# A change to a kernel

A Trainium2 kernel in raw Bass. Each change is traced through the code before it is run; then its result is given, and at the end why.

## The inputs

The reference program's inputs, by name, type and shape:

~~~text
L0_attn_x: float32 [4, 2048, 256]
L0_attn_norm_w: float32 [256]
L0_attn_norm_b: float32 [256]
L0_attn_in_proj_w: float32 [1024, 256]
L0_attn_conv_w_f: float32 [512, 1, 4]
L0_attn_conv_b_f: float32 [512]
L0_attn_x_proj_w_f: float32 [48, 512]
L0_attn_dt_proj_w_f: float32 [512, 16]
L0_attn_dt_proj_b_f: float32 [512]
L0_attn_A_log_f: float32 [512, 16]
L0_attn_D_f: float32 [512]
L0_attn_conv_w_r: float32 [512, 1, 4]
L0_attn_conv_b_r: float32 [512]
L0_attn_x_proj_w_r: float32 [48, 512]
L0_attn_dt_proj_w_r: float32 [512, 16]
L0_attn_dt_proj_b_r: float32 [512]
L0_attn_A_log_r: float32 [512, 16]
L0_attn_D_r: float32 [512]
L0_attn_out_proj_w: float32 [256, 512]
L0_ffn_attn_norm_w: float32 [256]
L0_ffn_ffn_norm_w: float32 [256]
L0_ffn_wq: float32 [256, 256]
L0_ffn_wk: float32 [64, 256]
L0_ffn_wv: float32 [64, 256]
L0_ffn_wo: float32 [256, 256]
L0_ffn_gate_w: float32 [8, 256]
L0_ffn_expert_w: float32 [8, 256, 256]
~~~

## The kernel

This version passes the check below. Parts that the changes do not touch are left out, as marked.

~~~python
import concourse.bass as bass
from concourse import mybir
from contextlib import ExitStack
F32 = mybir.dt.float32
BF16 = mybir.dt.bfloat16
F16 = mybir.dt.float16
ALU = mybir.AluOpType
ACT = mybir.ActivationFunctionType
AX = mybir.AxisListType
P = 128
C = 256
CK = C // P
CH = 512
TT = CH // P
HEADS, KVH, HD = 16, 4, 16
# ... lines 16 to 18 left out
DI, DS, DTR = 512, 16, 16
DM = DI // P
TAPS = 4
HALO = TAPS - 1
WIN = CH + 2 * HALO
UNITS = DM * DS
# ... lines 25 to 31 left out
    def sb(self, name, shape, dtype=F32):
        return self.ctx.enter_context(self.nc.sbuf_tensor(f"{self.tag}_{name}", shape, dtype))
    def sem(self, name):
        self.sems.append(self.nc.alloc_semaphore(f"{self.tag}_{name}"))
        return self.sems[-1]
# ... lines 37 to 47 left out
def hold(eng, sem, value, passed):
    eng.wait_ge(sem, value)
    eng.sem_inc(passed, 1)
def rows(ap, i):
    return ap[bass.ds(i * CH, CH), :].rearrange("(t p) c -> p t c", p=P)
def cols(ap, i):
    return ap[:, bass.ds(i * CH, CH)].rearrange("(m p) t -> p m t", p=P)
def make_constants(nc, psum, ident, spread, unscale, expand, w_norm, wqT, wkT, e_norm, expT, exp_high, exp_low):
    with Phase(nc, "const") as ph:
        sb, sem = ph.sb, ph.sem
# ... lines 58 to 61 left out
        most, root, both = sb("most", [P, 2]), sb("root", [P, 2]), sb("both", [P, 1])
# ... lines 63 to 67 left out
        made, w_in, squares, sums, largest, roots, small = (sem(n) for n in
# ... lines 69 to 158 left out
def ffn_in(nc, tag, psum, ident, spread, x, t_out, qp, kp, v_out, w_norm, wqT, wkT, wvT, B, S):
    NC = S // CH
    n_chunks = B * NC
    STORES = 16 * (1 + 2 * (CK + 1))
    with Phase(nc, tag) as ph:
        sb, sem = ph.sb, ph.sem
        xs = [sb(f"xs{p}", [P, TT, C]) for p in range(2)]
        tn = [sb(f"tn{p}", [P, TT, C]) for p in range(2)]
        an = sb("an", [P, TT, C])
# ... lines 168 to 182 left out
        dve_passed, sp_passed = sem("dve_passed"), sem("sp_passed")
# ... lines 184 to 187 left out
        stored = [sem("stored_even"), sem("stored_odd")]
# ... lines 189 to 352 left out
def attention(nc, tag, psum, ident, unscale, qp, kp, v_in, ao, B, S):
    NT_Q = S // P
    NQB = S // CH
    N = B * KVH
    NBUF = 3
# ... lines 358 to 368 left out
    LAG = 2
# ... lines 370 to 381 left out
    def back_close(s):
        back = s - LAG - 1
# ... lines 384 to 420 left out
    U = {}
# ... lines 422 to 430 left out
    place = {when: {use: n for n, use in enumerate(U[when])} for when in U}
# ... lines 432 to 441 left out
    with Phase(nc, tag) as ph:
        sb, sem = ph.sb, ph.sem
        Q = [sb(f"q{p}", [P, 2, REP // 2, HALF * P], F16) for p in range(NBUF)]
        K = [sb(f"k{p}", [P, S], F16) for p in range(NBUF)]
# ... lines 446 to 448 left out
        on = sb("on", [P, TT, REP, HD])
# ... lines 450 to 455 left out
        made, loaded = sem("made"), [sem(f"loaded{p}") for p in range(NBUF)]
        m_ps, m_red, n_max, mT_ps = sem("m_ps"), sem("m_red"), sem("n_max"), sem("mT_ps")
        m_high, m_low, m_in = sem("m_high"), sem("m_low"), sem("m_in")
        sp_passed, pool_passed, pe_passed = sem("sp_passed"), sem("pool_passed"), sem("pe_passed")
        s_ps, e_ready, masked, pv = sem("s_ps"), sem("e_ready"), sem("masked"), sem("pv")
        o_sb, oT_ps, recip, normed, stored = sem("o_sb"), sem("oT_ps"), sem("recip"), sem("normed"), sem("stored")
        BANK_O = 4
# ... lines 463 to 473 left out
        with nc.Block() as block:
# ... lines 475 to 546 left out
            def _(pe):
# ... lines 548 to 612 left out
                def step(it, par, when):
                    q, k = Q[par], K[par]
                    last = (par + 2) % NBUF
                    for s in range(NB):
# ... lines 617 to 632 left out
                        half = len(todo) // 4 * 2
# ... lines 634 to 755 left out
def ffn_out(nc, tag, psum, ident, expand, ao, t_in, x, x_out, w_norm, woT, gateT, exp_high, exp_low, n_chunks):
# ... lines 757 to 759 left out
    with Phase(nc, tag) as ph:
        sb, sem = ph.sb, ph.sem
# ... lines 762 to 785 left out
        w_in, we_in, ones, masks, sp_passed = sem("w_in"), sem("we_in"), sem("ones"), sem("masks"), sem("sp_passed")
# ... lines 787 to 793 left out
        stored = [sem("stored_even"), sem("stored_odd")]
        BANK_A, BANK_O, BANK_L, BANKS_E = 0, 2, 2, (4, 5, 6, 7)
# ... lines 796 to 802 left out
        with nc.Block() as block:
# ... lines 804 to 917 left out
            def _(act):
                act.wait_ge(w_in, 48)
                def first(i, par):
# ... lines 921 to 949 left out
            def _(dve):
# ... lines 951 to 1003 left out
                def add_experts(i, par, t, those):
                    if t == 0:
                        dve.wait_ge(comb_ready, i + 1)
                    for e in those:
# ... lines 1008 to 1012 left out
                        nc.vector.scalar_tensor_tensor(acc[:, e % 2, :], psum[:, BANKS_E[(n // 2) % 4], (e % 2) * C:(e % 2 + 1) * C],
                                                             comb[par][:, t, e:e + 1], so_far, ALU.mult, ALU.add).then_inc(added, 1)
                def finish(i, par, t):
                    dve.wait_ge(added, ADDED0 + TT * NE * i + (t + 1) * NE)
                    if t == 0:
                        dve.wait_ge(x_in[par], 16 * (i // 2 + 1))
                        dve.wait_ge(stored[par], 16 * (i // 2))
                    nc.vector.scalar_tensor_tensor(res[par][:, t, :], acc[:, (NE - 1) % 2, :], 0.5, xs[par][:, t, :],
                                                   ALU.mult, ALU.add).then_inc(r_ready, 1)
# ... lines 1022 to 1049 left out
def mamba_in(nc, tag, psum, ident, x, base, xp, zs, w_norm, b_norm, inT, B, S):
    NC = S // CH
    n_chunks = B * NC
    with Phase(nc, tag) as ph:
        sb, sem = ph.sb, ph.sem
        xs = [sb(f"xs{p}", [P, TT, C]) for p in range(2)]
        sn = sb("sn", [P, TT, C])
        an = sb("an", [P, TT, C])
# ... lines 1058 to 1075 left out
        dve_passed, sp_passed = sem("dve_passed"), sem("sp_passed")
# ... lines 1077 to 1085 left out
        X_BANKS, Z_BANKS = (2, 3), (4, 5)
# ... lines 1087 to 1094 left out
        with nc.Block() as block:
            @block.sync
            def _(sp):
                def load(i, par):
                    sp.dma_start(xs[par][:, :, :], rows(x, i)).then_inc(x_in[par], 16)
                def store_base(i, par):
                    sp.dma_start(rows(base, i), bs[par][:, :, :]).then_inc(b_stored[par], 16)
# ... lines 1102 to 1114 left out
                def step(i, par, nxt, more):
# ... lines 1116 to 1124 left out
                    sp.dma_start(cols(zs, i), zo[par][:, :, :]).then_inc(z_stored[par], 16)
# ... lines 1126 to 1133 left out
            def _(dve):
                nc.vector.memset(zero[:, :, :], 0.0).then_inc(zeroed, 1)
                nc.vector.memset(onesb[:, :], 1.0).then_inc(w_small, 1)
                def statistics(i, par):
# ... lines 1138 to 1144 left out
                    nc.vector.tensor_scalar(va[:, :], mv[:, :, 1], 1e-5, None, ALU.add).then_inc(small, 1)
# ... lines 1146 to 1150 left out
                    nc.vector.tensor_scalar(vc[:, :], vb[:, :], 1e-5, None, ALU.add).then_inc(small, 1)
# ... lines 1152 to 1163 left out
                def add_base(i, par):
                    dve.wait_ge(b_stored[par], 16 * (i // 2))
                    nc.vector.tensor_tensor(bs[par][:, :, :], xs[par][:, :, :], sn[:, :, :], ALU.add).then_inc(b_ready, 1)
                def weights():
# ... lines 1168 to 1170 left out
                    nc.vector.tensor_scalar(root_w[:, :], root_w[:, :], 1.0 / FULL, 1e-15, ALU.mult, ALU.add).then_inc(w_small, 1)
# ... lines 1172 to 1183 left out
                def copy_x(i, par, m):
# ... lines 1185 to 1187 left out
                    nc.vector.tensor_scalar(xo[par][:, m, :], psum[:, X_BANKS[m % 2], :], uw[:, 0:1], beta[:, m:m + 1],
                                            ALU.mult, ALU.add).then_inc(x_ready, 1)
# ... lines 1190 to 1220 left out
            def _(pe):
# ... lines 1222 to 1243 left out
                def project(i, par, half, m):
                    bank, made = ((X_BANKS, x_ps), (Z_BANKS, z_ps))[half]
                    pe.wait_ge((x_ready, z_ready)[half], READ0 + DM * i + m - 1)
# ... lines 1247 to 1251 left out
                    ins.then_inc(made, 1)
# ... lines 1253 to 1264 left out
            def _(act):
# ... lines 1266 to 1275 left out
                def parts(i, par):
                    act.wait_ge(aT_ps, i + 1)
                    act.wait_ge(a_low, i)
                    nc.scalar.activation(aT[:, :, :], psum[:, 0:CK, :], ACT.Copy, scale=UP).then_inc(aT_sb, 1)
                    if not (isinstance(i, int) and i < 2):
                        act.wait_ge(z_ps, DM * (i - 1))
                    nc.scalar.activation(ah[par][:, :, :], psum[:, 0:CK, :], ACT.Copy, scale=UP).then_inc(a_high, 1)
                act.wait_ge(w_in, 48)
                for k in range(CK):
                    nc.scalar.activation(sqb[:, k, :], wi[:, k, :], ACT.Square, scale=wn[:, k:k + 1]).then_inc(w_squares, 1)
# ... lines 1286 to 1289 left out
                for k in range(CK):
                    nc.scalar.activation(wh[:, k, :], wi[:, k, :], ACT.Copy, scale=sc[:, k:k + 1]).then_inc(w_high, 1)
# ... lines 1292 to 1299 left out
                    if more:
                        root(i + 2)
                phase_steps(act, step)
def mamba_scans(nc, tag, psum, ident, xp, y, both, weights, B, S):
    NC = S // CH
    N = B * NC
# ... lines 1306 to 1330 stand in the diff
        u = [sb(f"u{p}", [P, DM, CH]) for p in range(2)]
        dt = [sb(f"dt{p}", [P, DM, CH]) for p in range(2)]
        du = [sb(f"du{p}", [P, DM, CH]) for p in range(2)]
# ... lines 1334 to 1348 stand in the diff
        an = [sb(f"an{d}", [P, DM, DS]) for d in "fr"]
        wx = [sb(f"wx{d}", [P, DM, BC + DTR]) for d in "fr"]
        wt = [sb(f"wt{d}", [BC + DTR, DI]) for d in "fr"]
        bcd = [nc.dram_tensor(f"{tag}_bcd{p}", (BC, CH), F32, kind="Internal").ap() for p in range(2)]
        sp_passed, pool_passed, pe_passed = sem("sp_passed"), sem("pool_passed"), sem("pe_passed")
        cw_in, a_exp, a_neg, diags = (sem(n) for n in ("cw_in", "a_exp", "a_neg", "diags"))
        w_in = [sem("w_in_f"), sem("w_in_r")]
        cleared, win_in, cv_ps, cv_sb, u_ready = sem("cleared"), sem("win_in"), sem("cv_ps"), sem("cv_sb"), sem("u_ready")
        xp_ps, xd_sb, bT_ps, bT_sb = (sem(n) for n in ("xp_ps", "xd_sb", "bT_ps", "bT_sb"))
        bc_out, c_in, b_in = sem("bc_out"), [sem(f"c_in{n}") for n in range(NCS)], [sem("b_in_even"), sem("b_in_odd")]
        dt_ps, dt_read, logs, dt_ready, du_ready = sem("dt_ps"), sem("dt_read"), sem("logs"), sem("dt_ready"), sem("du_ready")
        exps, dt_added = sem("exps"), sem("dt_added")
# ... lines 1361 to 1366 stand in the diff
        def place(i, rev):
            return (8 * N - 1 - i) % N if rev else i % N
        def in_steps(eng, step):
            def alone(i):
                step(i, i % 2, i == 0, i % NC == 0, i % NC == NC - 1, lambda k: i + k >= N)
            def batches(first, count, rev):
                if count > 0:
                    with eng.Fori(0, count) as b:
                        for r in range(NC):
                            step(b * NC + first + r, r % 2, False, r == 0, r == NC - 1, lambda k: rev)
# ... lines 1377 to 1379 left out
            for i in range(max(N - NC, NC), N + NC):
                alone(i)
            batches(N + NC, B - 1, True)
        def chunk_of(i, par, n):
            return (i, par, n) if n < DS else (i + 1, 1 - par, n - DS)
        with nc.Block() as block:
            @block.sync
            def _(sp):
                def load(i, rev):
                    at = place(i, rev)
# ... lines 1390 to 1397 stand in the diff
                def row_c(i, par, n):
                    if n == 0:
                        hold(sp, bc_out, 16 * (i + 1), sp_passed)
                    sp.dma_start(cs[:, n % NCS, :], bcd[par][DS + n:DS + n + 1, :].to_broadcast([P, CH])).then_inc(c_in[n % NCS], 16)
                def row_b(i, par, j):
                    sp.dma_start(bs[(par * (NP % 2) + j) % 2][:, :], bcd[par][POOL_N[j]:POOL_N[j] + 1, :].to_broadcast([P, CH])
# ... lines 1404 to 1406 left out
                for d in range(2):
                    _, conv_b, xprojT, dtT, dt_b, a_log, d_w = weights[d]
                    for dst, src in ((cb[d][:, :], conv_b), (tb[d][:, :], dt_b), (dw[d][:, :], d_w), (an[d][:, :, :], a_log),
# ... lines 1410 to 1412 left out
                sp.wait_ge(cv_ps, DM)
                load(1, 1 >= N)
                store_bc(0, 0)
                for n in range(NCS):
                    row_c(0, 0, n)
                for j in range(2):
                    row_b(0, 0, j)
                def step(i, par, first, opens, ends, way):
                    for n in range(DS):
                        if n == 0:
                            hold(sp, cv_ps, DM * (i + 2), sp_passed)
# ... lines 1424 to 1437 stand in the diff
                            hold(sp, pool_b, b_count(i, n), sp_passed)
                            j = POOL_N.index(n) + 2
                            row_b(*((i, par, j) if j < NP else (i + 1, 1 - par, j - NP)))
                in_steps(sp, step)
                store(M - 1, True)
                sp.wait_ge(stored, 16 * M)
                sp.wait_ge(win_in, 16 * (M + 2))
                sp.wait_ge(bc_out, 16 * (M + 1))
                for n in range(NCS):
                    sp.wait_ge(c_in[n], 16 * (DS // NCS * M + 1))
                for p in range(2):
                    sp.wait_ge(b_in[p], 16 * len(range(p, NP * M + 2, 2)))
                sp.wait_ge(y_in, 16 * (N + 1))
            @block.gpsimd
            def _(pool):
                def softplus(i, par):
                    hold(pool, logs, DM * (i + 1), pool_passed)
                    nc.gpsimd.dma_start(dt[par][:, :, :], sp1[:, :, :], accum_op=ALU.add).then_inc(dt_added, 16)
                def times_u(i, par):
                    pool.wait_ge(dt_added, 16 * i)
                    pool.wait_ge(u_ready, i + 1)
                    nc.gpsimd.tensor_tensor(du[par][:, :, :], dt[par][:, :, :], u[par][:, :, :], ALU.mult).then_inc(du_ready, 1)
                def times_b(i, par, n):
                    turn, j = b_turn(par, n), POOL_N.index(n)
                    pool.wait_ge(b_in[turn], 16 * ((NP * i + j) // 2 + 1))
                    pool.wait_ge(du_ready, i + 1)
                    nc.gpsimd.tensor_tensor(dbp[:, :, :], du[par][:, :, :], bs[turn][:, :].unsqueeze(1).to_broadcast([P, DM, CH]),
                                            ALU.mult).then_inc(pool_b, 1)
                def step(i, par, first, opens, ends, way):
                    for n in range(DS):
                        pool.wait_ge(c_in[n % NCS], 16 * (DS // NCS * i + n // NCS + 1))
                        pool.wait_ge(carried, DS * i + n + 1)
                        nc.gpsimd.tensor_tensor(h[n % NH][:, :, :], h[n % NH][:, :, :],
                                                cs[:, n % NCS, :].unsqueeze(1).to_broadcast([P, DM, CH]), ALU.mult).then_inc(hc_ready, 1)
# ... lines 1472 to 1479 left out
            def _(pe):
                pe.wait_ge(w_in[0], 96)
                pe.wait_ge(diags, 2)
                def taps(m, js, bank, rev):
                    for j in js:
                        off = 2 * HALO - j if rev else j
# ... lines 1486 to 1502 stand in the diff
                    ins.then_inc(xp_ps, 1)
                def turn_b(i):
                    hold(pe, xd_sb, i + 1, pe_passed)
                    for t in range(TT):
                        ins = nc.tensor.transpose(psum[:, BANK_X, t * BC:(t + 1) * BC], xd[0:BC, t * P:(t + 1) * P], ident[0:BC, 0:BC])
                    ins.then_inc(bT_ps, 1)
                def dt_proj(i, m, rev, bank=BANK_X):
                    if m == 0:
                        pe.wait_ge(bT_sb, i + 1)
                    elif bank == BANK_X:
                        pe.wait_ge(dt_read, 2 * (DM * i + m))
                    nc.tensor.matmul(psum[:, bank, :], wt[rev][BC:BC + DTR, m * P:(m + 1) * P], xd[BC:BC + DTR, :],
                                     start=True, stop=True, tile_position=(BC, 0)).then_inc(dt_ps, 1)
                def row_b(i, par, n):
                    if n == 0:
                        pe.wait_ge(bT_sb, i + 1)
                    for t in range(TT):
                        ins = nc.tensor.transpose(psum[:, BANK_B, t * P:(t + 1) * P], bT[par][:, t, n:n + 1].to_broadcast([P, P]), ident[:, :])
                    ins.then_inc(b_ps, 1)
# ... lines 1522 to 1547 stand in the diff
                pe.wait_ge(win_in, 16)
                for m in range(DM):
                    taps(m, range(TAPS), m, False).then_inc(cv_ps, 1)
                x_proj(0, 0, False)
                turn_b(0)
                for m in range(DM):
                    dt_proj(0, m, False, m)
                row_b(0, 0, 0)
                pe.wait_ge(win_in, 32)
                for m in range(DM):
                    if m == DM - 1:
                        pe.wait_ge(dt_read, 2)
# ... lines 1560 to 1568 stand in the diff
                        if n == PE_TURN:
# ... lines 1570 to 1577 stand in the diff
                            add_other(i)
                        if n >= LAG:
# ... lines 1580 to 1588 stand in the diff
                act.wait_ge(w_in[0], 96)
                nc.scalar.activation(an[0][:, :, :], an[0][:, :, :], ACT.Exp).then_inc(a_exp, 1)
                def conv_out(i, par, m, rev):
                    act.wait_ge(cv_ps, DM * i + m + 1)
                    nc.scalar.activation(u[par][:, m, :], psum[:, BANK_X, :], ACT.Identity, bias=cb[rev][:, m:m + 1]).then_inc(cv_sb, 1)
                def silu(i, par):
                    act.wait_ge(cv_sb, DM * (i + 1))
                    nc.scalar.activation(u[par][:, :, :], u[par][:, :, :], ACT.Silu).then_inc(u_ready, 1)
                    nc.scalar.preload_act_table_set(EXP_LN)
                def split(i):
                    act.wait_ge(xp_ps, i + 1)
                    act.wait_ge(bc_out, 16 * i)
                    nc.scalar.activation(xd[:, :], psum[0:BC + DTR, BANK_X, :], ACT.Copy).then_inc(xd_sb, 1)
                def keep_b(i, par):
                    act.wait_ge(bT_ps, i + 1)
                    nc.scalar.activation(bT[par][:, :, :], psum[:, BANK_X, 0:TT * BC].rearrange("p (t n) -> p t n", n=BC), ACT.Copy
                                         ).then_inc(bT_sb, 1)
                def softplus_in(i, par, m, rev, bank=BANK_X):
                    act.wait_ge(dt_ps, DM * i + m + 1)
                    if m == 0 and isinstance(i, int) and i == 1:
# ... lines 1609 to 1614 stand in the diff
                    act.wait_ge(dt_read, 2 * (DM * i + m + 1))
                    nc.scalar.activation(sp1[:, m, :], sp1[:, m, :], ACT.Exp, scale=-1.0).then_inc(exps, 1)
                def softplus_ln(i, m):
                    act.wait_ge(exps, DM * i + m + 1)
                    nc.scalar.activation(sp1[:, m, :], sp1[:, m, :], ACT.Ln, bias=1.0).then_inc(logs, 1)
# ... lines 1620 to 1630 stand in the diff
                        nc.scalar.activation(u[i][:, m, :], psum[:, banks[m], :], ACT.Silu, bias=cb[0][:, m:m + 1]).then_inc(cv_sb, 1)
                    nc.scalar.preload_act_table_set(EXP_LN)
                    act.wait_ge(cv_sb, DM * (i + 1))
                    act.sem_inc(u_ready, 1)
                first_silu(0, range(DM))
                split(0)
                keep_b(0, 0)
                for m in range(DM):
                    softplus_in(0, 0, m, False, m)
                for m in range(DM):
                    softplus_exp(0, m)
                for m in range(DM):
                    softplus_ln(0, m)
# ... lines 1644 to 1649 stand in the diff
                    for k, (n, m) in enumerate(UNIT):
                        if k >= 2 or not first:
                            act.wait_ge(scanned, UNITS * i + k - 1)
                        if k == 0 and first:
                            act.wait_ge(dt_ready, 1)
                        elif k == 0:
                            act.wait_ge(dt_added, 16 * i)
# ... lines 1657 to 1666 stand in the diff
                            softplus_ln(i + 1, m)
                        if m != 1:
                            continue
                        if n == A_SPLIT:
                            split(i + 1)
                        if n == A_TURN:
# ... lines 1673 to 1687 stand in the diff
                nc.vector.memset(zeros[:, :], 0.0).then_inc(cleared, 1)
                def diagonals(d):
                    for m in range(DM):
                        for j in range(TAPS):
                            ins = nc.vector.tensor_scalar(cwd[d][:, m, j, :], ident[:, :], cw[d][:, m, j:j + 1], None, ALU.mult)
                    ins.then_inc(diags, 1)
                def skips(d):
                    for m in range(DM):
                        ins = nc.vector.tensor_scalar(dwd[d][:, m, :], ident[:, :], dw[d][:, m:m + 1], None, ALU.mult)
                    ins.then_inc(diags, 1)
                def negate(d):
                    dve.wait_ge(a_exp, d + 1)
                    nc.vector.tensor_scalar(an[d][:, :, :], an[d][:, :, :], -1.0, None, ALU.mult).then_inc(a_neg, 1)
# ... lines 1701 to 1709 left out
                def times_b(i, par, n):
                    dve.wait_ge(b_ps, b_count(i, n))
                    if n == 0:
                        dve.wait_ge(du_ready, i + 1)
                    nc.vector.tensor_tensor(db[b_turn(par, n)][:, :, :], du[par][:, :, :],
                                            psum[:, BANK_B, :].unsqueeze(1).to_broadcast([P, DM, CH]), ALU.mult).then_inc(dve_b, 1)
                dve.wait_ge(logs, DM)
                nc.vector.tensor_tensor(dt[0][:, :, :], sp1[:, :, :], dt[0][:, :, :], ALU.add).then_inc(dt_ready, 1)
                dve.wait_ge(dt_ready, 1)
                nc.vector.tensor_tensor(du[0][:, :, :], dt[0][:, :, :], u[0][:, :, :], ALU.mult).then_inc(du_ready, 1)
                times_b(0, 0, 0)
                negate(1)
# ... lines 1722 to 1728 stand in the diff
                            if not first:
                                dve.wait_ge(carried, DS * (i - 1) + n + 1)
                            if n == NH - 1 and not first:
                                dve.wait_ge(y_done, DM * i)
                            elif n >= NH:
# ... lines 1734 to 1745 stand in the diff
    n_chunks = B * NC
    STORES = 16 * (1 + 2 * (CK + 1))
    with Phase(nc, tag) as ph:
        sb, sem = ph.sb, ph.sem
        xs = [sb(f"xs{p}", [P, TT, C]) for p in range(2)]
        tn = [sb(f"tn{p}", [P, TT, C]) for p in range(2)]
        an = sb("an", [P, TT, C])
# ... lines 1753 to 1773 left out
        dve_passed, sp_passed = sem("dve_passed"), sem("sp_passed")
# ... lines 1775 to 1778 left out
        stored = [sem("stored_even"), sem("stored_odd")]
# ... lines 1780 to 1786 left out
        with nc.Block() as block:
            @block.sync
            def _(sp):
                def load(i, par):
                    sp.dma_start(ys[par][:, :, :], cols(y_in, i)).then_inc(y_loaded[par], 16)
                    sp.dma_start(zt[par][:, :, :], cols(z_in, i)).then_inc(y_loaded[par], 16)
                    sp.dma_start(bs[par][:, :, :], rows(base, i)).then_inc(loaded[par], 16)
                def store_x(i, par):
                    sp.dma_start(rows(x_out, i), xs[par][:, :, :]).then_inc(x_stored[par], 16)
                def store_t(i, par):
                    sp.dma_start(rows(t_out, i), tn[par][:, :, :]).then_inc(t_stored[par], 16)
# ... lines 1798 to 1811 left out
                def step(i, par, nxt, more):
                    b, token = i // NC, bass.ds((i % NC) * CH, CH)
                    def store_part(part):
                        for m in range(CK):
                            heads = bass.ds(b * HEADS + m * (P // HD), P // HD)
                            sp.dma_start(qp[heads, part, :, token], q2[par][:, part, m, :]).then_inc(stored[par], 16)
                        sp.dma_start(kp[bass.ds(b * KVH, KVH), part, :, token], k2[par][:, part, :]).then_inc(stored[par], 16)
# ... lines 1819 to 1828 left out
                    sp.dma_start(rows(v_out, i), vs[par][:, :, :]).then_inc(stored[par], 16)
# ... lines 1830 to 1832 left out
                for p in range(2):
                    sp.wait_ge(t_stored[p], 16 * (n_chunks // 2))
                    sp.wait_ge(stored[p], STORES * (n_chunks // 2))
# ... lines 1836 to 1851 left out
            def _(dve):
                def join(i, par):
                    dve.wait_ge(loaded[par], 16 * (i // 2 + 1))
                    dve.wait_ge(x_stored[par], 16 * (i // 2))
                    for n in range(2):
                        dve.wait_ge(o_ps, 2 * i + n + 1)
                        nc.vector.tensor_tensor(xs[par][:, 2 * n:2 * n + 2, :], psum[:, 6 + n, :].rearrange("p (t c) -> p t c", t=2),
                                                bs[par][:, 2 * n:2 * n + 2, :], ALU.add).then_inc(joined, 1)
                def statistics(i, par):
# ... lines 1861 to 1867 left out
                    nc.vector.tensor_scalar(va[:, :], mv[:, :, 1], 1e-5, None, ALU.add).then_inc(small, 1)
# ... lines 1869 to 1873 left out
                    nc.vector.tensor_scalar(vc[:, :], vb[:, :], 1e-6, None, ALU.add).then_inc(small, 1)
# ... lines 1875 to 1887 left out
                def split_low_q(i, par):
                    dve.wait_ge(stored[par], STORES * (i // 2))
# ... lines 1890 to 1958 left out
            def _(act):
# ... lines 1960 to 1964 left out
                def weigh(i, par):
# ... lines 1966 to 1968 left out
                    for k in range(CK):
                        nc.scalar.activation(aT[par][:, k, :], psum[:, k, :], ACT.Copy, scale=wn[:, k:k + 1]).then_inc(aT_sb, 1)
# ... lines 1971 to 1973 left out
                def step(i, par, nxt, more):
                    act.wait_ge(q_ps, i + 1)
                    act.wait_ge(stored[par], STORES * (i // 2))
                    nc.scalar.activation(q2[par][:, 0, :, :], psum[:, 2:4, :], ACT.Copy, scale=spread[:, 0:1]).then_inc(high, 1)
# ... lines 1978 to 1980 left out
                    nc.scalar.activation(k2[par][:, 0, :], psum[0:KW, 4, :], ACT.Copy, scale=spread[0:KW, 1:2]).then_inc(high, 1)
                    act.wait_ge(v_ps, i + 1)
                    nc.scalar.activation(vs[par][:, :, :], psum[:, 5, 0:TT * KW].rearrange("p (t n) -> p t n", n=KW),
                                         ACT.Copy).then_inc(v_ready, 1)
# ... lines 1985 to 1987 left out
def macaron_block(nc, x, out, f, m, B, S):
    NT, N = B * S, B * S // CH
    scratch = lambda name, shape, dtype=F32: nc.dram_tensor(name, shape, dtype, kind="Internal").ap()
    t = scratch("t", (NT, C))
    qp = scratch("q_parts", (B * HEADS, 2, HD, S), F16)
    kp = scratch("k_parts", (B * KVH, 2, HD, S), F16)
    v = scratch("v", (NT, KW))
    ao = scratch("ao", (NT, C))
    exp_high, exp_low = (scratch(n, (C, NE, C), F16) for n in ("exp_high", "exp_low"))
# ... lines 1997 to 2003 stand in the diff
        spread = ctx.enter_context(nc.sbuf_tensor("spread", [P, 2], F32))
        unscale = ctx.enter_context(nc.sbuf_tensor("unscale", [P, 1], F32))
        expand = ctx.enter_context(nc.sbuf_tensor("expand", [P, NE], F32))
        def attend(tag, x_in, x_out):
            attention(nc, f"{tag}_att", psum, ident, unscale, qp, kp, v, ao, B, S)
            ffn_out(nc, f"{tag}_out", psum, ident, expand, ao, t, x_in, x_out, f["norm2"], f["woT"], f["gateT"], exp_high, exp_low, N)
        make_constants(nc, psum, ident, spread, unscale, expand, f["norm1"], f["wqT"], f["wkT"], f["norm2"], f["expT"], exp_high, exp_low)
        ffn_in(nc, "ffn1_in", psum, ident, spread, x, t, qp, kp, v, f["norm1"], f["wqT"], f["wkT"], f["wvT"], B, S)
        attend("ffn1", x, x1)
        mamba_in(nc, "mamba_in", psum, ident, x1, base, xp, zs, m["norm_w"], m["norm_b"], m["inT"], B, S)
        mamba_scans(nc, "scan", psum, ident, xp, y, both,
# ... lines 2015 to 2018 left out
def kernel(**inputs):
# ... lines 2020 to 2023 left out
    B, S, _ = a["L0_attn_x"].shape
# ... lines 2025 to 2050 left out
~~~

## The check

Each version is built for the chip and then run in the instruction-level simulator with its race detector on. The run must end, and the outputs must be finite and agree with the reference within bounds. A version can fail by a data race, a semaphore race, a deadlock, NaN or inf, wrong values, a read of memory that it has not written, or a refusal by the build. The simulator fills memory that was never written with NaN and refuses most reads of bytes that still belong to an earlier tile.

## Change 1, to the kernel above

~~~diff
--- before.py
+++ after.py
@@ -1306,25 +1306,29 @@
     M = 2 * N
     BC = 2 * DS
     UNIT = [(n, m) for n in range(DS) for m in range(DM)]
-    NH, NCS = 4, 8
-    POOL_N = (3, 6, 9, 12, 15)
-    DVE_N = [n for n in range(DS) if n not in POOL_N]
+    NH, NCS, DBUF = 4, 8, 2
+    POOL_N, TURN_N = (4, 7, 10, 13), (2, 5, 11, 14)
+    DVE_N = [n for n in range(DS) if n not in POOL_N + TURN_N]
+    K = len(TURN_N)
     assert NC % 2 == 0 and DS % NH == DS % NCS == 0 and all(n >= 3 for n in POOL_N)
     LAST = (CH - 1, 0)
     LAG = 2
     FLIP = (slice(None), slice(None, None, -1))
     BANK_A, BANK_B, BANK_X = 4, 6, 7
     FREE = (BANK_A, BANK_A + 1, BANK_X, 0)
-    PE_X, PE_TURN, PE_DT, PE_CONV, PE_Y, SP_Y = 0, 2, 3, 7, 9, 11
-    A_SPLIT, A_TURN, A_SOFT, A_EXP, A_LN, A_SILU = 1, 3, 4, 8, 9, 15
+    PE_X, PE_TURN, PE_DT, PE_CONV, PE_Y, PE_BACK, PE_DU, SP_Y, SP_BACK = 0, 2, 3, 7, 9, 11, 14, 11, 14
+    A_SPLIT, A_TURN, A_SOFT, A_EXP, A_LN, A_SILU = 1, 3, 4, 8, 9, 14
     G_ADD, G_DU = 9, 11
     EXP_LN = "natural_log_exp_and_others"
     def b_count(i, n):
         made = POOL_N if n in POOL_N else DVE_N
         return len(made) * i + sum(z <= n for z in made)
+    def du_count(i, n):
+        return DM * (K * i + TURN_N.index(n))
     def b_turn(par, n):
-        made = POOL_N if n in POOL_N else DVE_N
-        return (par * (len(made) % 2) + made.index(n)) % 2
+        if n in DVE_N:
+            return (par * (len(DVE_N) % 2) + DVE_N.index(n)) % 2 if DBUF == 2 else 0
+        return (par * (len(POOL_N) % 2) + POOL_N.index(n)) % 2
     with Phase(nc, tag) as ph:
         sb, sem = ph.sb, ph.sem
         win = sb("win", [P, DM, WIN])
@@ -1334,15 +1338,18 @@
         sp1 = sb("sp1", [P, DM, CH])
         bT = [sb(f"bt{p}", [P, TT, BC]) for p in range(2)]
         xd = sb("xd", [BC + DTR, CH])
-        db = [sb(f"db{p}", [P, DM, CH]) for p in range(2)]
+        db = [sb(f"db{p}", [P, DM, CH]) for p in range(DBUF)]
+        duT = sb("dut", [P, TT, DI])
+        bdu = sb("bdu", [P, TT, DI])
+        dec = [sb(f"dec{p}", [P, CH]) for p in range(2)]
         dbp = sb("dbp", [P, DM, CH])
         h = [sb(f"h{p}", [P, DM, CH]) for p in range(NH)]
         cs = sb("cs", [P, NCS, CH])
         bs = [sb(f"bs{p}", [P, CH]) for p in range(2)]
         state = sb("state", [P, DS, DM])
         zeros = sb("zeros", [P, DM])
-        yo = sb("yo", [P, DM, CH])
-        yi = sb("yi", [P, DM, CH])
+        yo = sb("yo", [P, TT, DI])
+        yi = sb("yi", [P, TT, DI])
         cw, cb, tb, dw = ([sb(f"{n}{d}", [P, DM, TAPS] if n == "cw" else [P, DM]) for d in "fr"] for n in ("cw", "cb", "tb", "dw"))
         cwd = [sb(f"cwd{d}", [P, DM, TAPS, P]) for d in "fr"]
         dwd = [sb(f"dwd{d}", [P, DM, P]) for d in "fr"]
@@ -1361,6 +1368,7 @@
         b_ps, decay = sem("b_ps"), sem("decay")
         dve_b, pool_b = sem("dve_b"), sem("pool_b")
         scanned, carried, hc_ready, summed = sem("scanned"), sem("carried"), sem("hc_ready"), sem("summed")
+        duT_ps, duT_sb, bdu_sb, db_ps, back_ps, y_back = (sem(n) for n in ("duT_ps", "duT_sb", "bdu_sb", "db_ps", "back_ps", "y_back"))
         y_done, y_read, stored = sem("y_done"), sem("y_read"), sem("stored")
         y_in, y_added = sem("y_in"), sem("y_added")
         NP = len(POOL_N)
@@ -1390,8 +1398,12 @@
                     sp.dma_start(win[:, :, :], xp[:, bass.ds(at // NC, 1), bass.ds((at % NC) * CH, WIN)]
                                  .rearrange("(m p) o t -> p m (o t)", p=P)).then_inc(win_in, 16)
                 def store(i, rev):
-                    hold(sp, y_read, DM * (i + 1), sp_passed)
-                    sp.dma_start(cols((y, both)[rev], place(i, rev)), yo[:, :, :]).then_inc(stored, 16)
+                    if rev:
+                        hold(sp, y_back, DM * (i - N + 1), sp_passed)
+                        sp.dma_start(cols(both, place(i, True)), sp1[:, :, :]).then_inc(stored, 16)
+                    else:
+                        hold(sp, y_read, TT * (i + 1), sp_passed)
+                        sp.dma_start(rows(y, place(i, False)), yo[:, :, :]).then_inc(stored, 16)
                 def store_bc(i, par):
                     hold(sp, xd_sb, i + 1, sp_passed)
                     sp.dma_start(bcd[par], xd[0:BC, :]).then_inc(bc_out, 16)
@@ -1424,14 +1436,14 @@
                             load(i + 2, way(2))
                         if n == 2:
                             store_bc(i + 1, 1 - par)
-                        if n == 3 and not first:
+                        if n == (SP_BACK if way(-1) else 3) and not first:
                             store(i - 1, way(-1))
                         if n == 5 and way(0) and not way(-1):
                             hold(sp, stored, 16 * i, sp_passed)
-                            sp.dma_start(yi[:, :, :], cols(y, place(i, True))).then_inc(y_in, 16)
+                            sp.dma_start(yi[:, :, :], rows(y, place(i, True))).then_inc(y_in, 16)
                         if n == SP_Y and way(0):
                             hold(sp, y_added, DM * (i - N + 1), sp_passed)
-                            sp.dma_start(yi[:, :, :], cols(y, place(i + 1, True))).then_inc(y_in, 16)
+                            sp.dma_start(yi[:, :, :], rows(y, place(i + 1, True))).then_inc(y_in, 16)
                         hold(sp, hc_ready, DS * i + n + 1, sp_passed)
                         row_c(*chunk_of(i, par, n + NCS))
                         if n in POOL_N:
@@ -1486,17 +1498,17 @@
                         ins = nc.tensor.matmul(psum[:, bank, :], cwd[rev][:, m, j, :], win[:, m, off:off + CH],
                                                start=j == 0, stop=j == TAPS - 1)
                     return ins
-                def conv(i, m, half, rev):
-                    if m == 0 and half == 0:
+                def conv(i, m, rev):
+                    if m == 0:
                         pe.wait_ge(win_in, 16 * (i + 1))
                         pe.wait_ge(dt_read, 2 * DM * i)
-                    elif half == 0:
+                    else:
                         pe.wait_ge(cv_sb, DM * i + m)
-                    ins = taps(m, range(half * TAPS // 2, (half + 1) * TAPS // 2), BANK_X, rev)
-                    if half:
-                        ins.then_inc(cv_ps, 1)
+                    taps(m, range(TAPS), BANK_X, rev).then_inc(cv_ps, 1)
                 def x_proj(i, par, rev):
                     pe.wait_ge(u_ready, i + 1)
+                    if not (isinstance(i, int) and i == 0):
+                        pe.wait_ge(duT_sb, TT * i)
                     for m in range(DM):
                         ins = nc.tensor.matmul(psum[0:BC + DTR, BANK_X, :], wx[rev][:, m, :], u[par][:, m, :],
                                                start=m == 0, stop=m == DM - 1)
@@ -1522,26 +1534,55 @@
                 def next_row_b(i, par, n):
                     pe.wait_ge(dve_b, b_count(i, n))
                     after = n + 1
-                    while after % DS in POOL_N:
+                    while after % DS not in DVE_N:
                         after += 1
                     row_b(*chunk_of(i, par, after))
                 def skip(i, par, first, rev):
-                    for m in range(DM):
+                    for t in range(TT):
                         if not first:
-                            pe.wait_ge(y_read, DM * (i - 1) + m + 1)
-                        nc.tensor.matmul(psum[:, m, :], dwd[rev][:, m, :], u[par][:, m, :], start=True, stop=False)
+                            pe.wait_ge(y_read, TT * (i - 1) + t + 1)
+                        for m in range(DM):
+                            nc.tensor.matmul(psum[:, t, m * P:(m + 1) * P], u[par][:, m, t * P:(t + 1) * P], dwd[rev][:, m, :],
+                                             start=m == 0, stop=False, skip_group_check=True)
                 def add_other(i):
                     pe.wait_ge(y_in, 16 * (i - N + 1))
-                    for m in range(DM):
-                        nc.tensor.matmul(psum[:, m, :], ident[:, :], yi[:, m, :], start=False, stop=False).then_inc(y_added, 1)
+                    for t in range(TT):
+                        nc.tensor.matmul(psum[:, t, :], ident[:, :], yi[:, t, :], start=False, stop=False, skip_group_check=True
+                                         ).then_inc(y_added, 1)
                 def sum_state(i, n):
                     pe.wait_ge(hc_ready, DS * i + n + 1)
-                    for m in range(DM):
-                        ins = nc.tensor.matmul(psum[:, m, :], ident[:, :], h[n % NH][:, m, :], start=False, stop=n == DS - 1)
+                    for t in range(TT):
+                        for m in range(DM):
+                            ins = nc.tensor.matmul(psum[:, t, m * P:(m + 1) * P], h[n % NH][:, m, t * P:(t + 1) * P], ident[:, :],
+                                                   start=False, stop=n == DS - 1, is_transpose=True, skip_group_check=True)
                         if n == DS - 1:
                             ins.then_inc(y_done, 1)
                     if n < DS - 1:
                         ins.then_inc(summed, 1)
+                def back(i, m):
+                    pe.wait_ge(y_read, TT * (i + 1))
+                    if m:
+                        pe.wait_ge(y_back, DM * (i - N) + m)
+                    else:
+                        pe.wait_ge(cv_sb, DM * (i + 4) if not (isinstance(i, int) and i == M - 1) else DM * (M + 2))
+                    for t in range(TT):
+                        ins = nc.tensor.transpose(psum[:, BANK_X, t * P:(t + 1) * P], yo[:, t, m * P:(m + 1) * P], ident[:, :])
+                    ins.then_inc(back_ps, 1)
+                def turn_du(i, par, t, bank=BANK_X):
+                    pe.wait_ge(du_ready, i + 1)
+                    if bank == BANK_X and t:
+                        pe.wait_ge(duT_sb, TT * i + t)
+                    for m in range(DM):
+                        ins = nc.tensor.transpose(psum[:, bank, m * P:(m + 1) * P], du[par][:, m, t * P:(t + 1) * P], ident[:, :])
+                    ins.then_inc(duT_ps, 1)
+                def turn_back(i, n, m):
+                    k = DM * n + m
+                    if m == 0:
+                        pe.wait_ge(bdu_sb, du_count(i, n) // DM * TT + TT)
+                    pe.wait_ge(scanned, UNITS * i + k - 1)
+                    for t in range(TT):
+                        ins = nc.tensor.transpose(psum[:, BANK_A + k % 2, t * P:(t + 1) * P], bdu[:, t, m * P:(m + 1) * P], ident[:, :])
+                    ins.then_inc(db_ps, 1)
                 def all_weights():
                     pe.wait_ge(w_in[1], 112)
                     pe.wait_ge(diags, 4)
@@ -1560,9 +1601,16 @@
                     taps(m, range(TAPS), FREE[m], False).then_inc(cv_ps, 1)
                 next_row_b(0, 0, 0)
                 all_weights()
+                pe.wait_ge(dt_read, 2 * DM)
+                pe.wait_ge(cv_sb, 2 * DM)
+                for t in range(TT):
+                    turn_du(0, 0, t, t)
                 def step(i, par, first, opens, ends, way):
                     for n in range(DS):
-                        if (n + 1) % DS not in POOL_N:
+                        if n in TURN_N:
+                            for m in range(DM):
+                                turn_back(i, n, m)
+                        if (n + 1) % DS in DVE_N:
                             next_row_b(*chunk_of(i, par, n + 1))
                         if n == PE_X:
                             x_proj(i + 1, 1 - par, way(1))
@@ -1570,8 +1618,16 @@
                             turn_b(i + 1)
                         if PE_DT <= n < PE_DT + DM:
                             dt_proj(i + 1, n - PE_DT, way(1))
-                        if PE_CONV <= n < PE_CONV + 2 * DM:
-                            conv(i + 2, (n - PE_CONV) // 2, (n - PE_CONV) % 2, way(2))
+                        if PE_CONV <= n < PE_CONV + DM:
+                            conv(i + 2, n - PE_CONV, way(2))
+                        if PE_BACK <= n <= PE_BACK + 2 and way(-1):
+                            back(i - 1, (0, 1, 3)[n - PE_BACK])
+                        if n >= PE_DU:
+                            if n == PE_DU and way(-1):
+                                pe.wait_ge(y_back, DM * (i - N))
+                            elif n == PE_DU:
+                                pe.wait_ge(cv_sb, DM * (i + 3))
+                            turn_du(i + 1, 1 - par, 2 * (n - PE_DU))
                         if n == LAG:
                             skip(i, par, first, way(0))
                         if n == PE_Y and way(0):
@@ -1580,9 +1636,16 @@
                             sum_state(i, n - LAG)
                         elif not first:
                             sum_state(i - 1, DS + n - LAG)
+                        if n == PE_BACK + 1 and way(-1):
+                            back(i - 1, 2)
+                        if n >= PE_DU:
+                            turn_du(i + 1, 1 - par, 2 * (n - PE_DU) + 1)
                 in_steps(pe, step)
                 for n in range(DS - LAG, DS):
                     sum_state(M - 1, n)
+                pe.wait_ge(duT_sb, TT * (M + 1))
+                for m in range(DM):
+                    back(M - 1, m)
             @block.scalar
             def _(act):
                 nc.scalar.preload_act_table_set(EXP_LN)
@@ -1609,6 +1672,7 @@
                         act.wait_ge(dt_ready, 1)
                     elif m == 0 and not (isinstance(i, int) and i == 0):
                         act.wait_ge(dt_added, 16 * (i - 1))
+                        act.wait_ge(stored, 16 * (i - 2))
                     nc.scalar.activation(sp1[:, m, :], psum[:, bank, :], ACT.Abs, bias=tb[rev][:, m:m + 1]).then_inc(dt_read, 1)
                     nc.scalar.activation(dt[par][:, m, :], psum[:, bank, :], ACT.Relu, bias=tb[rev][:, m:m + 1]).then_inc(dt_read, 1)
                 def softplus_exp(i, m):
@@ -1620,11 +1684,30 @@
                 def carry(n, ends, rev):
                     kept = zeros[:, :] if ends else h[n % NH][:, :, LAST[rev]]
                     nc.scalar.activation(state[:, n, :], kept, ACT.Copy).then_inc(carried, 1)
-                def read_y(i, m):
-                    act.wait_ge(y_done, DM * i + m + 1)
+                def read_y(i, t, rev):
+                    act.wait_ge(y_done, TT * i + t + 1)
+                    if t == 0 and not rev:
+                        act.wait_ge(stored, 16 * i)
+                    elif t == 0:
+                        act.wait_ge(back_ps, DM * (i - N))
+                        if isinstance(i, int) and i == N:
+                            act.wait_ge(stored, 16 * N)
+                    nc.scalar.activation(yo[:, t, :], psum[:, t, :], ACT.Copy).then_inc(y_read, 1)
+                def keep_back(i, m, ahead):
+                    act.wait_ge(back_ps, DM * (i - N) + m + 1)
                     if m == 0:
-                        act.wait_ge(stored, 16 * i)
-                    nc.scalar.activation(yo[:, m, :], psum[:, m, :], ACT.Copy).then_inc(y_read, 1)
+                        act.wait_ge(dt_added, 16 * (i + ahead))
+                    nc.scalar.activation(sp1[:, m, :], psum[:, BANK_X, :], ACT.Copy).then_inc(y_back, 1)
+                def keep_du(i, t, bank=BANK_X):
+                    act.wait_ge(duT_ps, TT * i + t + 1)
+                    nc.scalar.activation(duT[:, t, :], psum[:, bank, :], ACT.Copy).then_inc(duT_sb, 1)
+                def times_b(i, par, n, t, first):
+                    if t == 0:
+                        act.wait_ge(duT_sb, TT * (i + 1))
+                        act.wait_ge(bT_sb, i + 1)
+                        if not (first and n == TURN_N[0]):
+                            act.wait_ge(db_ps, du_count(i, n))
+                    nc.scalar.activation(bdu[:, t, :], duT[:, t, :], ACT.Copy, scale=bT[par][:, t, n:n + 1]).then_inc(bdu_sb, 1)
                 def first_silu(i, banks):
                     for m in range(DM):
                         act.wait_ge(cv_ps, DM * i + m + 1)
@@ -1644,6 +1727,8 @@
                 first_silu(1, FREE)
                 act.wait_ge(w_in[1], 112)
                 nc.scalar.activation(an[1][:, :, :], an[1][:, :, :], ACT.Exp).then_inc(a_exp, 1)
+                for t in range(TT):
+                    keep_du(0, t, t)
                 act.wait_ge(a_neg, 2)
                 act.wait_ge(cleared, 2)
                 def step(i, par, first, opens, ends, way):
@@ -1657,10 +1742,18 @@
                         if m == 1 and (n or not first):
                             act.wait_ge(scanned, UNITS * i + DM * n)
                             carry((n - 1) % DS, ends if n else opens, way(0 if n else -1))
-                        nc.scalar.activation(psum[:, BANK_A + k % 2, :], dt[par][:, m, :], ACT.Exp, scale=an[way(0)][:, m, n:n + 1]
-                                             ).then_inc(decay, 1)
+                        kept = dec[k % 2][:, :] if n in TURN_N else psum[:, BANK_A + k % 2, :]
+                        nc.scalar.activation(kept, dt[par][:, m, :], ACT.Exp, scale=an[way(0)][:, m, n:n + 1]).then_inc(decay, 1)
                         if n == LAG and not first:
-                            read_y(i - 1, m)
+                            read_y(i - 1, m, way(-1))
+                        if n + 2 in TURN_N and m == 3:
+                            times_b(i, par, n + 2, 0, first)
+                        if n + 1 in TURN_N and m < 3:
+                            times_b(i, par, n + 1, m + 1, first)
+                        if (n, m) in ((12, 0), (12, 3), (13, 1), (13, 3)) and way(-1):
+                            keep_back(i - 1, ((12, 0), (12, 3), (13, 1), (13, 3)).index((n, m)), 2)
+                        if (n, m) in ((14, 3), (15, 0), (15, 2), (15, 3)):
+                            keep_du(i + 1, ((14, 3), (15, 0), (15, 2), (15, 3)).index((n, m)))
                         if n == A_EXP:
                             softplus_exp(i + 1, m)
                         if n == A_LN:
@@ -1673,15 +1766,17 @@
                             keep_b(i + 1, 1 - par)
                         if A_SOFT <= n < A_SOFT + DM:
                             softplus_in(i + 1, 1 - par, n - A_SOFT, way(1))
-                        if n > PE_CONV and (n - PE_CONV) % 2 == 0:
-                            conv_out(i + 2, par, (n - PE_CONV) // 2 - 1, way(2))
+                        if PE_CONV < n <= PE_CONV + DM:
+                            conv_out(i + 2, par, n - PE_CONV - 1, way(2))
                         if n == A_SILU:
                             silu(i + 2, par)
                 in_steps(act, step)
                 act.wait_ge(scanned, UNITS * M)
                 carry(DS - 1, True, True)
+                for t in range(TT):
+                    read_y(M - 1, t, True)
                 for m in range(DM):
-                    read_y(M - 1, m)
+                    keep_back(M - 1, m, 1)
             @block.vector
             def _(dve):
                 nc.vector.memset(state[:, :, :], 0.0).then_inc(cleared, 1)
@@ -1722,7 +1817,7 @@
                 def step(i, par, first, opens, ends, way):
                     for k, (n, m) in enumerate(UNIT):
                         if m == 0:
-                            if (n + 1) % DS not in POOL_N:
+                            if (n + 1) % DS in DVE_N:
                                 if k or not first:
                                     dve.wait_ge(scanned, UNITS * i + k)
                                 times_b(*chunk_of(i, par, n + 1))
@@ -1734,12 +1829,20 @@
                                 dve.wait_ge(summed, (DS - 1) * i + n - NH + 1)
                             elif not first:
                                 dve.wait_ge(summed, (DS - 1) * (i - 1) + n + DS - NH + 1)
-                            dve.wait_ge(pool_b if n in POOL_N else dve_b, b_count(i, n))
-                        made_b = dbp if n in POOL_N else db[b_turn(par, n)]
+                            if n in POOL_N:
+                                dve.wait_ge(pool_b, b_count(i, n))
+                            elif n in DVE_N:
+                                dve.wait_ge(dve_b, b_count(i, n))
                         dve.wait_ge(decay, UNITS * i + k + 1)
                         flip = FLIP[way(0)]
-                        nc.vector.tensor_tensor_scan(h[n % NH][:, m, flip], psum[:, BANK_A + k % 2, flip], made_b[:, m, flip],
-                                                     state[:, n, m:m + 1], ALU.mult, ALU.add).then_inc(scanned, 1)
+                        ring = psum[:, BANK_A + k % 2, flip]
+                        if n in TURN_N:
+                            dve.wait_ge(db_ps, du_count(i, n) + m + 1)
+                            a_t, b_t = dec[k % 2][:, flip], ring
+                        else:
+                            a_t, b_t = ring, (dbp if n in POOL_N else db[b_turn(par, n)])[:, m, flip]
+                        nc.vector.tensor_tensor_scan(h[n % NH][:, m, flip], a_t, b_t, state[:, n, m:m + 1], ALU.mult, ALU.add
+                                                     ).then_inc(scanned, 1)
                 in_steps(dve, step)
 def mamba_out_ffn_in(nc, tag, psum, ident, spread, y_in, z_in, base, outT, x_out, t_out, qp, kp, v_out, w_norm, wqT, wkT, wvT, B, S):
     NC = S // CH
@@ -1997,7 +2100,7 @@
     x1, x2 = scratch("x1", (NT, C)), scratch("x2", (NT, C))
     base = scratch("base", (NT, C))
     xp = scratch("xp", (DI, B, S + 2 * HALO))
-    zs, y, both = (scratch(n, (DI, NT)) for n in ("zs", "y", "both"))
+    zs, both, y = scratch("zs", (DI, NT)), scratch("both", (DI, NT)), scratch("y", (NT, DI))
     with ExitStack() as ctx:
         psum = ctx.enter_context(nc.psum_tensor("psum", [P, 8, CH], F32))
         ident = ctx.enter_context(nc.sbuf_tensor("ident", [P, P], F32))
~~~

### Trace

1. Hunks in order.
- Constants: POOL_N=(4,7,10,13), TURN_N=(2,5,11,14), DVE_N=(0,1,3,6,8,9,12,15), K=4, and the slots PE_BACK, PE_DU and SP_BACK. A_SILU moves 15→14. `b_turn` and `du_count` change.
- Buffers: `duT`, `bdu`, `dec` added; `yo`, `yi` become [P,TT,DI].
- Six semaphores added.
- SP: reverse stores now read `sp1`, at n=14; forward stores and `yi` loads use `rows(y, ...)`.
- PE: whole `conv` per slot; `x_proj` waits `duT_sb`; `skip`, `add_other` and `sum_state` build a token-major y in banks 0-3; `back` and `turn_du` use BANK_X; `turn_back` uses BANK_A+k%2.
- ACT: `softplus_in` waits `stored`; `read_y`, `keep_back`, `keep_du` and `times_b` are new or changed; a new tail.
- DVE: the scan takes `dec` and the ring bank for TURN_N.
- DRAM: `y` becomes (NT, DI).

2. SBUF space per partition, in bytes.
- win 8288; u, dt, du 49152; sp1 8192; bT 1024; xd 2048; db 16384. Subtotal 85088.
- duT and bdu 16384, dec 4096, dbp 8192, h 32768, cs 16384, bs 4096. Subtotal 167008.
- state and zeros 272, yo and yi 16384, small weights 224, cwd 16384, dwd 4096, an 512, wx 1536, wt 4096. Subtotal 210512.
- ident 512 plus a few dozen bytes of outer tensors gives about 211070. The Trainium skill's SBUF page gives about 208 KiB usable, 212992. It fits by less than 2 KB, leaving aside any alignment padding.

3. Values of the y sum. Does `skip` lose parts of a bank? For bank t, m=0 has `start=True`, which clears the bits of the whole bank. Blocks m=1..3 with start=False then overwrite their own columns and set bits. `u[:, m, t]` as lhsT against the diagonal gives [token, channel]. `add_other` adds through the identity, and `sum_state` adds h.T. The PSUM page limits its "never accumulates" rule to 1- and 2-byte transposes; these are fp32. It does not spell out fp32 accumulation, so a small risk stays. DRAM layouts agree: y is stored and loaded by `rows`, while both goes out through `back`, again channel-major as `cols(both)`.

4. Ring for TURN_N. Example n=2, m=0, k=8: `turn_back` waits `scanned >= UNITS*i+7`, so scan 6, the last reader of that bank, is done. The scan waits `db_ps >= du_count+1` and `decay`. ACT next writes the same bank or `dec` slot at k=10, after `scanned >= 9`, so scan 8 is done. Operands are one SBUF and one PSUM tensor input, legal for VectorE. This closes.

5. `bdu` and `duT`. For turn 5, t=0 is written at (3,3) after `db_ps >= du_count(i,5)`, so turn 2's transposes are finished; t=1..3 follow at (4,0..2). `turn_back` waits `bdu_sb >= TT*(K*i+2)`, exactly two groups. In the last group (14), t=3 is written at (13,2), before `keep_du(i+1)` at (14,3) replaces duT. The first group waits `duT_sb >= 4*(i+1)`.

6. BANK_X in step i. `x_proj(i+1)` waits duT_sb 4*(i+1), so the last `keep_du(i)` has read. `conv` at 7..10 waits dt_read 8*(i+2) and then cv_sb. `back(i-1,0)` at 11 waits cv_sb 4*(i+3), which is all of conv(i+2). `turn_du` at 14 waits y_back 4*(i-N), or cv_sb 4*(i+3) up to step N. Each hand-over has its wait.

7. Deadlock in that chain? PE at n=12 waits y_back for m=0, made by ACT at (12,0), which needs scans through k=46. PE has already issued turn_back(11,3), whose wait is scanned 46. `back(2)` waits for (12,3), k=51, scans through 49; scan n=12 needs `summed` through state 8, issued at n=10. `turn_du` t=1 at n=14 waits for (14,3), scans through 57; n=14 needs sums through 10, issued at n=12. At n=15, t=3 waits for (15,2), and scan n=15 needs sums through 11, issued at 13. No cycle.

8. Prologue: `turn_du(0,0,t,t)` writes banks 0-3 after cv_sb 8 and dt_read 8. `skip(0)` at n=2 has no y_read wait; do ACT reads of banks 0-3 precede it? x_proj(1) at n=0 waits duT_sb 4 on the same PE queue. Closed.

9. `sp1` now has two lives. In step i, `softplus_in(i+1)` writes it at n=4..7, the accumulating DMA reads it (dt_added to 16*(i+1)), then `keep_back(i-1,m,2)` writes it from (12,0), with `act.wait_ge(dt_added, 16 * (i + ahead))` = 16*(i+1). That read is covered. Then `store(i-1, way(-1))` at n=14 issues `sp.dma_start(cols(both, place(i, True)), sp1[:, :, :])`. In step i+1, `act.wait_ge(stored, 16 * (i - 2))` with argument i+2 gives 16*i, the completion of store(i-1). Steady steps are ordered. At i=N+1 the wait is 16*N, issued in step N+1; it closes too.

10. The tail, with N=2 as the smallest case (NC is even), M=4. In step 3, softplus_in(4) waits stored 16*2=32: stores 0 and 1. keep_back(2) writes sp1 at 12..13. SP at n=14 issues store(2), reading all of sp1, which will bring stored to 48. ACT then leaves the loop: `read_y(M - 1, t, True)` and `keep_back(M - 1, m, 1)`. Who makes ACT wait for 48?

11. Candidates. `read_y(3,0,True)` waits back_ps 4*(3-2)=4; its stored wait needs `i == N`, but i=3 and N=2, and in general M-1=2N-1 exceeds N. `keep_back(3,0,1)` waits back_ps 5 and dt_added 16*4=64. The softplus DMA for chunk 4 is separate from the store. PE's back(3,0) waits y_read 16, cv_sb DM*(M+2)=24 and duT_sb 20; none comes from the store. SP waits y_back for store(3) and stored 64 only afterwards.

12. Could a later SP DMA give an order? After store(2) at n=14, SP issues only row_c for n=14 and 15, rows 6 and 7 of chunk 4. Their c_in values are awaited only by SP's closing waits, not by Pool or ACT. `carried` and `hc_ready` for states 14 and 15 rest on earlier rows. The skill's DMA page gives the completion semaphore as the ordering a kernel has. Nothing therefore orders the store(M-2) read of sp1 before `nc.scalar.activation(sp1[:, m, :], psum[:, BANK_X, :], ACT.Copy)` of keep_back(M-1). The printed ACT tail contains no further wait on `stored`.

13. Remaining `stored` use: store(M-1) can start with store(M-2) in flight, but the following wait is for the full 16*M, so it is sound. `yo` is safe in the tail: back_ps 4*(M-1-N) covers PE's reads of chunk M-2.

14. Weighing: counts, banks and the slot schedule close. The one uncovered pair is the DMA read of `sp1` for chunk M-2 against ACT's tail write for chunk M-1. The missing edge does not depend on B or S. Actual overlap depends on DMA time against the last two states, but the ordering is absent on every schedule, so the race detector should report it. Lesser risks are fp32 transpose accumulation and the tight SBUF total. A data race on `sp1` at the end of the scan phase is the forecast.

Verdict before the run: it fails with a data race (chance of passing: 13 in 100).

### Result

The version failed with a data race.

~~~text
RaceCondition: Single-core race (core 0)
WRITE(scan_sp1) without proper synchronization with prior op READ(scan_sp1) that updates scan_stored to 496, but this WRITE only waited on scan_stored >= 480. The prior op is SDMA packets on HWDGE queue of SP (qSPDynamicHW) engines 0,1,2,3,4,5,6,7,8,9,10,11,12,13,14,15 (#1512 on engine 0).
Prior Instruction I-21417 :  SP DMACopy out=[dt.float32@both_set:R[SP_tmp_21415][[8192, 128], [1048576, 4], [1, 512]], R64[SP_bcreg1_lo:SP_bcreg1_hi]] in=[dt.float32@scan_sp1_set:[[2048, 128], [512, 4], [1, 512]], R64[SP_bcreg1_lo:SP_bcreg1_hi]] queue=qSPDynamicHW mode=Copy oob_is_err=True cce_op=AluOpType.bypass single_packet=False ant_dge_precooked=True  update:S[scan_stored]+=16
Current Instruction I-41105 : ACT Activation wait:S[scan_dt_added]>=512 out=[dt.float32@scan_sp1_set:[[2048, 128], [1, 512]]] in=[dt.float32@psum_set+3584:[[4096, 128], [1, 512]], 0, 1, 0] func=ActivationFunctionType.Copy  update:S[scan_y_back]++1
Prior Instruction Traceback:
  File 
~~~

## Trying a fix

Steps 10 to 12 found this. With M=32, 496 is 16*(M-1), completing store(M-2); ACT's 480 is `softplus_in(M)`; 512 is `keep_back(M-1)`'s `dt_added`. The tail must supply `stored >= 16*(M-1)`; loop iterations already get theirs from `softplus_in`. The traceback is cut.

~~~diff
--- before.py
+++ after.py
@@ -1776,4 +1776,5 @@
                 for t in range(TT):
                     read_y(M - 1, t, True)
+                act.wait_ge(stored, 16 * (M - 1))
                 for m in range(DM):
                     keep_back(M - 1, m, 1)
~~~

The wait puts all four tail writes of `sp1` after store(M-2) has landed. store(M-1) needs `y_back` from those writes, so its increment is ordered after the wait and adds no semaphore race. SP issues store(M-2) without anything from the tail, so no cycle arises. The remaining risk is values hidden by the stop, chiefly fp32 transposes accumulating in `sum_state`; passing remains the likelier outcome. Chance of passing: 85 in 100.

The patched version passed the check.

The pass confirms that one wait on `stored` closes the reported race and uncovers no second fault; the patched version was not run on a chip. It cures the fault and orders only what is needed, since each tail copy overwrites a slice of `sp1` that the store reads. A wait for `16 * i` on `stored` beside `dt_added` in `keep_back` would order the pair too.

## Why change 1 failed

The deciding rule comes from the Trainium skill's DMA page: the completion semaphore is the ordering a kernel has. In the passing kernel the store read `yo`, and `read_y` waited `act.wait_ge(stored, 16 * i)` at m == 0. The change keeps that wait in reverse only for i == N, where a forward store has read `yo`. Later reverse stores read `sp1`, and the tail's `keep_back`, which overwrites it, has no such wait. A chip could therefore store some of chunk 31's values as chunk 30's. Whether the two overlap on a chip was not run.

The trace in hindsight. The forecast was right, by the real cause. Steps 10 to 12 decided it, and they hold: none of `read_y`, `keep_back`, PE or a later SP transfer makes ACT wait for store(M-2). The patched version shows that, in the check, the fp32 transposes into the open sums of step 3, the SBUF total of step 2 and the slot schedule of step 7 are accepted. The chip's behaviour for fp32 transpose accumulation was not run.

To carry over. When an SP DMA reads a buffer that a compute engine writes again, check that each later write is ordered after the DMA's completion, by a wait on the writer's own engine or through a chain of waits. Include the tail after the loop, where the loop's next-step wait no longer comes in between.
